# A change to a kernel

A Trainium2 kernel in raw Bass. Each change is traced through the code before it is run; then its result is given, and at the end why.

## The inputs

The reference program's inputs, by name, type and shape:

~~~text
x: float32 [16, 64, 256]
ctx_2048: float32 [16, 64, 256]
L0_xattn_wq: float32 [256, 256]
L0_xattn_bq: float32 [256]
L0_xattn_wkv: float32 [512, 256]
L0_xattn_bkv: float32 [512]
L0_xattn_wp: float32 [256, 256]
L0_xattn_bp: float32 [256]
L0_ffn_gate_weight: float32 [8, 256]
L0_ffn_gate_w: float32 [8, 176, 256]
L0_ffn_up_w: float32 [8, 176, 256]
L0_ffn_down_w: float32 [8, 256, 176]
L0_ffn_sh_gate_w: float32 [352, 256]
L0_ffn_sh_up_w: float32 [352, 256]
L0_ffn_sh_down_w: float32 [256, 352]
L1_xattn_Wq: float32 [256, 2048]
L1_xattn_Wk: float32 [256, 2048]
L1_xattn_Wv: float32 [256, 2048]
L1_xattn_Wo: float32 [2048, 256]
L1_ffn_W: float32 [256, 256]
L1_ffn_b: float32 [256]
L1_ffn_lora_A: float32 [8, 16, 256]
L1_ffn_lora_B: float32 [8, 256, 16]
L1_ffn_gate_w: float32 [8, 256]
L1_ffn_gate_b: float32 [8]
L2_xattn_Wh: float32 [2, 128, 128]
L2_xattn_wg_w: float32 [256, 256]
L2_xattn_wo_w: float32 [256, 256]
L2_xattn_gn_gamma: float32 [256]
L2_xattn_gn_beta: float32 [256]
L2_ffn_Wg: float32 [256, 8]
L2_ffn_W1: float32 [8, 256, 704]
L2_ffn_W3: float32 [8, 256, 704]
L2_ffn_W2: float32 [8, 704, 256]
L3_ffn_W_q: float32 [256, 128]
L3_ffn_keys: float32 [2, 64, 64]
L3_ffn_down_embed: float32 [512, 256]
L3_ffn_up_embed: float32 [512, 256]
L3_ffn_gate_w: float32 [256, 1024]
L3_ffn_up_w: float32 [256, 1024]
L3_ffn_down_w: float32 [1024, 256]
~~~

## The kernel

This version passes the check below. Parts that the changes do not touch are left out, as marked.

~~~python
from contextlib import ExitStack, contextmanager
import concourse.bass as bass
import numpy as np
from concourse import mybir
F32 = mybir.dt.float32
I32 = mybir.dt.int32
U32 = mybir.dt.uint32
ALU = mybir.AluOpType
ACT = mybir.ActivationFunctionType
AX = mybir.AxisListType
P = 128
T = 1024
D = 256
KB = D // P
NT = T // P
SEQ = 64
SEQS = T // SEQ
LOADED = 16
# ... lines 19 to 22 left out
EXPERTS = 8
SLOTS = 2 * T // P + EXPERTS - 1
# ... lines 25 to 28 left out
class Chain:
    def __init__(self, eng, sem, passed):
        self.eng, self.sem, self.passed, self.base, self.n = eng, sem, passed, 0, 0
    def step(self, ins):
        ins.then_inc(self.sem, 1)
        self.n += 1
        self.eng.wait_ge(self.sem, self.base + self.n)
# ... lines 36 to 38 left out
    def wait(self):
        self.eng.wait_ge(self.sem, self.base + self.n)
    def step_fixed(self, ins):
        self.step(ins)
        self.apart()
    def apart(self):
        self.eng.sem_inc(self.passed, 1)
    @contextmanager
    def loop(self, trips, per):
        start = self.base + self.n
        with self.eng.Fori(0, trips) as i:
            self.base, self.n = i * per + start, 0
            yield i
            assert self.n == per, (self.n, per)
        self.base, self.n = start + trips * per, 0
class Core:
    def __init__(self, nc, ctx, dram):
# ... lines 56 to 65 stand in the diff
    def chain(self, eng, name):
        if name not in self.chains:
            self.chains[name] = Chain(eng, self.sem(name + "_own"), self.passed)
        return self.chains[name]
class Arena:
    def __init__(self, buf, width):
        self.buf, self.width, self.at = buf, width, 0
    def take(self, *dims, dt=F32, rows=P):
        n = int(np.prod(dims))
        assert self.at + n <= self.width, (self.at, n, self.width)
        ap = self.buf[0:rows, self.at:self.at + n]
        self.at += n
        if dt != F32:
            ap = ap.bitcast(dt)
        if len(dims) > 1:
            names = "abcde"[:len(dims)]
            ap = ap.rearrange(f"p ({' '.join(names)}) -> p {' '.join(names)}",
                              **{c: d for c, d in zip(names[1:], dims[1:])})
        return ap
def bc(ap, axis, n):
    shape = list(ap.shape)
    return ap.unsqueeze(axis).broadcast_to(shape[:axis] + [n] + shape[axis:])
def shared(nc, ctx, dram):
    k = Core(nc, ctx, dram)
    k.X = k.sb("X", [P, NT, D])
    k.CTXT = k.sb("CTXT", [P, KB, T])
    k.XNT = k.sb("XNT", [P, KB, T])
    k.xs = [k.sb(f"xs{p}", [P, D]) for p in (0, 1)]
    k.xT = [k.sb(f"xT{p}", [P, KB, P]) for p in (0, 1)]
    k.st = [k.sb(f"st{p}", [P, 6]) for p in (0, 1)]
    k.mv = [k.sb(f"mv{p}", [P, 2]) for p in (0, 1)]
    k.ve = [k.sb(f"ve{p}", [P, 1]) for p in (0, 1)]
    k.rstd = [k.sb(f"rstd{p}", [P, 1]) for p in (0, 1)]
    k.ident = k.sb("ident", [P, P])
    k.ones = k.sb("ones", [P, P])
    k.tri = k.sb("tri", [P, P])
    k.lower = k.sb("lower", [P, EXPERTS, EXPERTS])
# ... lines 103 to 108 stand in the diff
    k.late = k.sb("late", [P, 8800])
    k.x_tile = k.sem("x_tile")
    k.ctx_ld = k.sem("ctx_ld")
    k.const = k.sem("const")
    k.masks = k.sem("masks")
    k.passed = k.sem("passed")
    k.ln_var = k.sem("ln_var")
    k.ln_rstd = k.sem("ln_rstd")
    k.ln_out = k.sem("ln_out")
    k.xt_ps = k.sem("xt_ps")
    k.xt_sb = k.sem("xt_sb")
    k.z_ld = k.sem("z_ld")
    k.CONST = 12
    return k
def constants(k):
    def pool(e):
        e.memset(k.ident[:, :], 0.0).then_inc(k.const, 1)
        e.memset(k.ones[:, :], 1.0).then_inc(k.const, 1)
        e.memset(k.tri[:, :], 1.0).then_inc(k.const, 1)
        e.memset(k.lower[:, :, :], 1.0).then_inc(k.const, 1)
        e.memset(k.zeros[:, :], 0.0).then_inc(k.const, 1)
        e.memset(k.half[:, :], -0.5).then_inc(k.const, 1)
        e.iota(k.slot_no[:, :], pattern=[[1, SLOTS]], base=0, channel_multiplier=0,
               allow_small_or_imprecise_dtypes=True).then_inc(k.const, 1)
        e.wait_ge(k.const, 7)
        e.affine_select(out=k.ident[:, :], in_=k.ident[:, :], compare_op=ALU.not_equal, fill=1.0,
                        base=0, pattern=[[-1, P]], channel_multiplier=1).then_inc(k.const, 1)
        e.affine_select(out=k.tri[:, :], in_=k.tri[:, :], compare_op=ALU.is_ge, fill=0.0,
                        base=-1, pattern=[[1, P]], channel_multiplier=-1).then_inc(k.const, 1)
        e.affine_select(out=k.lower[:, :, :], in_=k.lower[:, :, :], compare_op=ALU.is_ge, fill=0.0,
                        base=-1, pattern=[[1, EXPERTS], [-1, EXPERTS]], channel_multiplier=0)\
# ... lines 140 to 145 stand in the diff
        e.wait_ge(k.const, k.CONST)
        e.wait_ge(k.ctx_ld, 16)
    def act(e):
# ... lines 149 to 154 stand in the diff
            .then_inc(k.z_ld, 16)
    return dict(sp=sp, pool=pool, pe=pe, act=act, dve=dve)
def ln_stats_dve(e, k, ch, t, p):
    ch.step_fixed(e.bn_stats(k.st[p][:, :], k.X[:, t, :]))
    ch.step(e.bn_aggr(k.mv[p][:, :], k.st[p][:, :]))
    e.tensor_scalar(k.ve[p][:, :], k.mv[p][:, 1:2], LN_EPS, None, ALU.add).then_inc(k.ln_var, 1)
def ln_rstd_pool(e, k, at, p):
    e.wait_ge(k.ln_var, at + 1)
    e.tensor_tensor(k.rstd[p][:, :], k.ve[p][:, :], k.half[:, :], ALU.pow).then_inc(k.ln_rstd, 1)
def ln_norm_dve(e, k, at, t, p):
    e.wait_ge(k.ln_rstd, at + 1)
    e.wait_ge(k.xt_ps, at + 1)
    return e.tensor_scalar(k.xs[p][:, :], k.X[:, t, :], k.mv[p][:, 0:1], k.rstd[p][:, 0:1],
                           ALU.subtract, ALU.mult)
def ln_pair_dve(e, k, ch, at0, i):
    for p in (0, 1):
        ln_stats_dve(e, k, ch, i * 2 + p, p)
    for p in (0, 1):
        ln_norm_dve(e, k, i * 2 + (at0 + p), i * 2 + p, p).then_inc(k.ln_out, 1)
def pairs_ahead(ch, per, normalise, body):
    with ch.loop(NT // 2 - 1, per) as i:
        body(i, lambda: normalise(i + 1))
    body(NT // 2 - 1, lambda: None)
def ln_tiles_dve(e, k, ch, at0, free=None, then=None):
    def stats(i):
        for p in (0, 1):
            ln_stats_dve(e, k, ch, i * 2 + p, p)
    def body(i, ahead):
        for p in (0, 1):
            if free:
                free(i, p)
            ln_norm_dve(e, k, i * 2 + (at0 + p), i * 2 + p, p).then_inc(k.ln_out, 1)
# ... lines 187 to 192 left out
def ln_turn_pe(e, k, at, p, b):
    e.wait_ge(k.ln_out, at + 1)
    e.wait_ge(k.xt_sb, at + 1)
    for kb in range(KB):
        ins = e.transpose(k.bank[:, b, kb * P:(kb + 1) * P], k.xs[p][:, kb * P:(kb + 1) * P],
                          k.ident[:, :])
    ins.then_inc(k.xt_ps, 1)
def ln_copy_act(e, k, at, dst, b):
    e.wait_ge(k.xt_ps, at + 1 + CREDIT)
    e.copy(dst, k.bank[:, b, 0:D].rearrange("p (k m) -> p k m", k=KB)).then_inc(k.xt_sb, 1)
def qdq_dve(e, ch, src, dst, s3):
    am, s, rs = s3[:, 0:1], s3[:, 1:2], s3[:, 2:3]
    ch.step(e.tensor_reduce(am, src, AX.X, ALU.max, apply_absolute_value=True))
    ch.step(e.tensor_scalar(s, am, 1.0 / 127.0, 1e-8, ALU.mult, ALU.max))
    ch.step(e.reciprocal(rs, s))
    ch.step(e.tensor_scalar(dst, src, rs, 127.0, ALU.mult, ALU.min))
    ch.step(e.tensor_scalar(dst, dst, -127.0, ROUND, ALU.max, ALU.add))
    return e.tensor_scalar(dst, dst, ROUND, s, ALU.subtract, ALU.mult)
QDQ_STEPS = 5
def mm(e, out, pairs, start=True, stop=True):
    for n, (a, b) in enumerate(pairs):
        ins = e.matmul(out, a, b, start=start and n == 0, stop=stop and n == len(pairs) - 1)
    return ins
def attention_qdq(k, l):
    H, HD = 16, 16
    HB = P // HD
    at0 = 8 * l
    done0 = LOADED + 8 * l
    A = Arena(k.arena_buf, 16200)
    W = Arena(k.early, 13200)
# ... lines 223 to 228 left out
    kbd = [A.take(KB, 2, HB, SEQ) for _ in (0, 1)]
    qT = [A.take(KB, P) for _ in (0, 1)]
    kT = [A.take(KB, P) for _ in (0, 1)]
    cd = [A.take(KB, 2, 2, SEQ) for _ in (0, 1)]
    vbd = [A.take(2, H // 2, 2, HD) for _ in (0, 1)]
    pr = [A.take(H, SEQ) for _ in (0, 1)]
    pT = [A.take(H // 2, P) for _ in (0, 1)]
    oT = [A.take(KB, P) for _ in (0, 1)]
    mx = [A.take(H) for _ in (0, 1)]
    sm = [A.take(H) for _ in (0, 1)]
    ri = [A.take(H) for _ in (0, 1)]
    os = [A.take(D) for _ in (0, 1)]
    tmp = [A.take(D) for _ in (0, 1)]
    s3 = [A.take(3) for _ in range(4)]
# ... lines 243 to 248 stand in the diff
        for dst, src in ((wn[0], g["wq"]), (wn[1], g["wp"]), (wk, g["wkT"]), (wv, g["wvT"]),
                         (bqk, g["bqk"]), (bv, g["bv"].partition_broadcast(P)),
                         (bp, g["bp"].partition_broadcast(P))):
            e.dma_start(dst, src).then_inc(S["w_ld"], 16)
    def pool(e):
        e.memset(mask, 1.0).then_inc(k.masks, 1)
        for p in (0, 1):
            e.memset(vbd[p], 0.0).then_inc(k.masks, 1)
        e.wait_ge(k.masks, masks0 + 3)
        e.affine_select(out=mask, in_=mask, compare_op=ALU.is_ge, fill=0.0, base=0,
                        pattern=[[-HD, HB], [0, SEQ]], channel_multiplier=1).then_inc(k.masks, 1)
        e.wait_ge(k.masks, masks0 + 4)
        e.affine_select(out=mask, in_=mask, compare_op=ALU.is_ge, fill=0.0, base=HD - 1,
                        pattern=[[HD, HB], [0, SEQ]], channel_multiplier=-1).then_inc(k.masks, 1)
        e.wait_ge(k.masks, masks0 + 5)
        with e.Fori(0, NT // 2) as i:
            for p in (0, 1):
                ln_rstd_pool(e, k, i * 2 + (at0 + p), p)
            for p in (0, 1):
                t = i * 2 + p
                e.wait_ge(S["v_ps"], i * 2 + (p + 1))
                for kb in range(KB):
                    ins = e.tensor_copy(
                        cd[p][:, kb], bc(k.CTXT[:, kb, bass.ds(t * P, P)]
                                         .rearrange("p (b m) -> p b m", b=2), 2, 2))
                ins.then_inc(S["cd"], 1)
            for p in (0, 1):
                e.wait_ge(S["k_sb"], i * 2 + (p + 1))
                for kb in range(KB):
                    for b in (0, 1):
                        ins = e.tensor_tensor(kbd[p][:, kb, b], bc(kT[p][:, kb, b * SEQ:(b + 1) * SEQ], 1, HB),
                                              mask, ALU.mult)
                ins.then_inc(S["kbd"], 1)
    def dve(e):
        ch = k.chain(e, "dve")
        def normalise(i):
            for p in (0, 1):
                ln_stats_dve(e, k, ch, i * 2 + p, p)
            for p in (0, 1):
                ch.step(ln_norm_dve(e, k, i * 2 + (at0 + p), i * 2 + p, p))
                qdq_dve(e, ch, k.xs[p][:, :], k.xs[p][:, :], s3[p]).then_inc(k.ln_out, 1)
        e.wait_ge(k.x_tile, done0)
# ... lines 291 to 295 left out
        def body(i, ahead):
            for p in (0, 1):
                e.wait_ge(S["v_ps"], i * 2 + (p + 1 + CREDIT))
# ... lines 299 to 305 left out
                ins.then_inc(S["v_sb"], 1)
            for p in (0, 1):
                e.wait_ge(S["s_ps"], i * 2 + (p + 1))
                s = k.bank[:, 4 * p + 2:4 * p + 4, :].rearrange("p b (h m) -> p (b h) m", m=SEQ)
                ch.step(e.tensor_reduce(mx[p], s, AX.X, ALU.max))
                e.tensor_tensor(pr[p], s, bc(mx[p], 2, SEQ), ALU.subtract).then_inc(S["d_sb"], 1)
            for p in (0, 1):
                e.wait_ge(S["p_sb"], i * 2 + (p + 1))
                ch.step(e.tensor_reduce(sm[p], pr[p], AX.X, ALU.add))
                e.reciprocal(ri[p], sm[p])
            for p in (0, 1):
                e.wait_ge(S["pt_ps"], i * 2 + (p + 1))
                e.tensor_copy(pT[p][:, 4:8], k.bank[:, 4 * p + 3, :].rearrange("p (h m) -> p h m", m=P))\
                    .then_inc(S["pt_dve"], 1)
            ahead()
            for p in (0, 1):
                e.wait_ge(S["o_ps"], i * 2 + (p + 1))
# ... lines 323 to 325 left out
                qdq_dve(e, ch, os[p], os[p], s3[p]).then_inc(S["o_sb"], 1)
            for p in (0, 1):
                t = i * 2 + p
                e.wait_ge(S["y_ps"], i * 2 + (p + 1))
                ch.step(e.tensor_tensor(tmp[p], k.bank[:, 4 * p, 0:D], bp, ALU.add))
                e.tensor_tensor(k.X[:, t, :], k.X[:, t, :], tmp[p], ALU.add).then_inc(k.x_tile, 1)
        pairs_ahead(ch, 2 * (2 + (1 + QDQ_STEPS) + 1 + 1 + (1 + QDQ_STEPS) + 1), normalise, body)
    def act(e):
# ... lines 334 to 336 left out
        with e.Fori(0, NT // 2) as i:
            for p in (0, 1):
                ln_copy_act(e, k, i * 2 + (at0 + p), k.xT[p][:, :, :], 4 * p)
            for p in (0, 1):
                e.wait_ge(S["qk_ps"], i * 2 + (p + 1))
                for dst, n, sem in ((kT[p], 2, "k_sb"), (qT[p], 0, "q_sb")):
# ... lines 343 to 346 left out
            for p in (0, 1):
                e.wait_ge(S["d_sb"], i * 2 + (p + 1))
                e.activation(pr[p], pr[p], ACT.Exp, scale=float(HD) ** -0.5).then_inc(S["p_sb"], 1)
            for p in (0, 1):
                e.wait_ge(S["pt_ps"], i * 2 + (p + 1))
                e.copy(pT[p][:, 0:4], k.bank[:, 4 * p + 2, :].rearrange("p (h m) -> p h m", m=P))\
                    .then_inc(S["pt_act"], 1)
            for p in (0, 1):
                e.wait_ge(S["ot_ps"], i * 2 + (p + 1))
                e.copy(oT[p], k.bank[:, 4 * p + 1, 0:D].rearrange("p (k m) -> p k m", k=KB))\
                    .then_inc(S["ot_sb"], 1)
    def pe(e):
        bank = k.bank
        e.sem_inc(S["v_ps"], CREDIT)
# ... lines 361 to 368 left out
        with e.Fori(0, NT // 2) as i:
            for p in (0, 1):
                e.wait_ge(k.x_tile, i * 2 + (done0 + p - 1))
                ln_turn_pe(e, k, i * 2 + (at0 + p), p, 4 * p)
            for p in (0, 1):
# ... lines 374 to 381 left out
                ins.then_inc(S["qk_ps"], 1)
                e.wait_ge(S["cd"], i * 2 + (p + 1))
# ... lines 384 to 386 left out
                ins.then_inc(S["v_ps"], 1)
            for p in (0, 1):
                e.wait_ge(S["q_sb"], i * 2 + (p + 1))
                e.wait_ge(S["kbd"], i * 2 + (p + 1))
# ... lines 391 to 395 left out
                ins.then_inc(S["s_ps"], 1)
            for p in (0, 1):
                e.wait_ge(S["p_sb"], i * 2 + (p + 1))
# ... lines 399 to 401 left out
                ins.then_inc(S["pt_ps"], 1)
            for p in (0, 1):
                e.wait_ge(S["pt_act"], i * 2 + (p + 1))
                e.wait_ge(S["pt_dve"], i * 2 + (p + 1))
                e.wait_ge(S["v_sb"], i * 2 + (p + 1))
# ... lines 407 to 411 left out
                ins.then_inc(S["o_ps"], 1)
            for p in (0, 1):
                e.wait_ge(S["o_sb"], i * 2 + (p + 1))
# ... lines 415 to 417 left out
                ins.then_inc(S["ot_ps"], 1)
            for p in (0, 1):
                e.wait_ge(S["ot_sb"], i * 2 + (p + 1))
                mm(e, bank[:, 4 * p, 0:D], [(oT[p][:, kb], wT[1][:, kb]) for kb in range(KB)])\
                    .then_inc(S["y_ps"], 1)
# ... lines 423 to 434 left out
def experts(k, l, F, chunk, sizes, wbuf, shared_expert, prefix):
    E = EXPERTS
    NC = F // chunk
    NB = len(sizes)
    at0, done0 = 8 * l, LOADED + 8 * l
    DEEP = 3
    full = [n for n, s in enumerate(sizes) if s == sizes[0]]
    A = Arena(k.arena_buf, 16200)
    XN = A.take(NT, D)
    W = Arena(wbuf, wbuf.shape[1])
# ... lines 445 to 469 left out
    S = {n: k.sem(f"{prefix}_" + n) for n in
         ("w_ld", "w0", "w1", "w2", "xn", "lg_ps", "lg_sb", "routed", "scat", "gu_ps", "hs",
          "h_sb", "ht_ps", "ht_act", "ht_dve", "xg", "xgt_ps", "xgt_sb", "y_ps", "y_sb",
          "y_st0", "y_st1", "y_st2", "ga0", "ga1")}
# ... lines 474 to 491 left out
    def after(r, p):
        return (r, p + 1) if p < DEEP - 1 else (r + 1, 0)
    def sp(e):
        if not shared_expert:
            e.wait_ge(k.x_tile, LOADED + 8 * min(l, 2))
# ... lines 497 to 503 left out
        def body(s, r, p, first, last):
            if not first:
                e.wait_ge(S["y_ps"], s)
            v = e.value_load(eid[0:1, bass.ds(s, 1)] if not isinstance(s, int) else eid[0:1, s:s + 1],
                             min_val=0, max_val=E - 1)
            e.dma_start(wgu[p], g[prefix + "_gu"][bass.ds(v, 1)].rearrange("e p k f -> p (e k) f")).then_inc(wsem[p], 16)
# ... lines 510 to 513 left out
            if nf < NB:
                e.dma_start(wd[p][0:sizes[-1], NB - 1],
                            g[prefix + "_d"][bass.ds(v, 1), nf * sizes[0]:F].rearrange("e p d -> p (e d)")).then_inc(wsem[p], 16)
# ... lines 517 to 521 left out
    def pool(e):
        e.sem_inc(S["xn"], CREDIT)
        with e.Fori(0, NT // 2) as i:
            for p in (0, 1):
                ln_rstd_pool(e, k, i * 2 + (at0 + p), p)
            for p in (0, 1):
                t = i * 2 + p
                e.wait_ge(k.ln_out, i * 2 + (at0 + p + 1))
                e.tensor_copy(XN[:, bass.ds(t, 1)].rearrange("p a d -> p (a d)"), k.xs[p][:, :]).then_inc(S["xn"], 1)
# ... lines 531 to 539 left out
        for t in range(NT):
            p = t % 2
            if t >= 2:
                e.wait_ge(k.x_tile, done0 + t - 1)
            for q in (0, 1):
                e.indirect_dma_start(ya[2 * p + q], None, yg_d,
                                     bass.IndirectOffsetOnAxis(ap=idx[:, q, t:t + 1], axis=0)).then_inc(gsem[p], 16)
    def dve(e):
        ch = k.chain(e, "dve")
        e.sem_inc(S["lg_sb"], CREDIT)
# ... lines 550 to 694 left out
        bank = k.bank
        e.sem_inc(S["y_ps"], CREDIT)
# ... lines 697 to 764 left out
def attention_wide(k, l):
    H, HD = 16, 128
    HALF = T // 2
    at0, done0 = 8 * l, LOADED + 8 * l
    A = Arena(k.arena_buf, 16200)
    W = Arena(k.late, 8800)
# ... lines 771 to 777 left out
    pT = A.take(NT, P)
    cT = A.take(T)
    mx, sm, ri = A.take(NT), A.take(NT), A.take(NT)
    S = {n: k.sem("a2_" + n) for n in
         ("w0", "w1", "o0", "o1", "s_ps", "d_sb", "p_sb", "pb", "qk_ps", "qk_sb", "v_ps", "v_sb", "pt_ps",
          "pt_act", "pt_dve", "wo_ps", "wo_sb", "c_ps", "c_sb")}
    wsem, osem = [S["w0"], S["w1"]], [S["o0"], S["o1"]]
    g = k.dram
    masks0 = k.count_masks(1)
    QK0, VB, TB, CB, SB_ = 0, 2, 2, 4, 6
# ... lines 788 to 813 left out
        ch = k.chain(e, "dve")
# ... lines 815 to 825 left out
            e.tensor_tensor(s_sb, s, bc(mx, 2, SEQ), ALU.subtract).then_inc(S["d_sb"], 1)
# ... lines 827 to 896 left out
    def pe(e):
        bank = k.bank
# ... lines 899 to 914 left out
        def scores(h, p):
            e.wait_ge(S["qk_sb"], h * 4 + (4 + 2))
            for t in range(NT):
                for b in (0, 1):
                    c = slice((2 * t + b) * SEQ, (2 * t + b + 1) * SEQ)
                    ins = e.matmul(bank[b * SEQ:(b + 1) * SEQ, SB_, t * SEQ:(t + 1) * SEQ], qT[p][:, c], kT[p][:, c],
                                   start=True, stop=True)
            ins.then_inc(S["s_ps"], 1)
        def turn_p(h):
# ... lines 924 to 927 left out
            ins.then_inc(S["pt_ps"], 1)
        def out_proj(h, p, half, last=False):
            e.wait_ge(osem[p], half * 16 + 16)
            e.wait_ge(S["c_sb"], h + 1)
            for j in range(4):
                if last and j >= 2:
                    e.wait_ge(k.x_tile, done0 + 2 * (j - 1))
# ... lines 935 to 941 left out
        def pv(h, p):
            e.wait_ge(S["pt_act"], h + 1)
            e.wait_ge(S["pt_dve"], h + 1)
# ... lines 945 to 948 left out
        def head(h, p, half, first=False, last=False):
            scores(h, p)
            if not last:
# ... lines 952 to 954 left out
                e.wait_ge(S["v_sb"], h + 2)
            turn_p(h)
            if not first:
                e.wait_ge(S["qk_sb"], h * 4 + (8 + 2 if not last else 4 + 2))
# ... lines 959 to 961 left out
        head(0, 0, 0, first=True)
# ... lines 963 to 968 left out
class Stages:
    def __init__(self, sem, *names):
        self.sem, self.names = sem, names
    def at(self, i, p, name):
# ... lines 973 to 975 left out
    def wait(self, e, i, p, name):
        e.wait_ge(self.sem, self.at(i, p, name))
def tiles(e):
    return e.Fori(0, NT // 2)
def lora_mixture(k, l):
    E, R = EXPERTS, 16
    at0, done0 = 8 * l, LOADED + 8 * l
    A = Arena(k.arena_buf, 16200)
    W = Arena(k.late[:, 2100:4100], 2000)
# ... lines 985 to 987 left out
    bias, gb = W.take(D), W.take(E)
    lg = [A.take(1, E) for _ in (0, 1)]
    ex = [A.take(1, E) for _ in (0, 1)]
# ... lines 991 to 995 left out
    tmp = [A.take(D) for _ in (0, 1)]
    ld = k.sem("l3_ld")
    pe_ = Stages(k.sem("l3_pe"), "xa", "turn", "y")
# ... lines 999 to 1001 left out
    def sp(e):
        for dst, src in ((ga, g["l3_ga"]), (wt, g["l3_w"]), (lb, g["l3_b"]),
                         (bias, g["l3_bias"].partition_broadcast(P)), (gb, g["l3_gb"].partition_broadcast(P))):
            e.dma_start(dst, src).then_inc(ld, 16)
# ... lines 1006 to 1009 left out
    def dve(e):
        ch = k.chain(e, "dve")
        e.wait_ge(ld, 16 * 5)
        def body(i, ahead):
# ... lines 1014 to 1028 left out
            for p in (0, 1):
# ... lines 1030 to 1032 left out
                e.tensor_tensor(k.X[:, t, :], k.X[:, t, :], tmp[p], ALU.add).then_inc(k.x_tile, 1)
        ln_pair_dve(e, k, ch, at0, 0)
        pairs_ahead(ch, 2 * (2 + 2 + RANK_STEPS + 4 + 1), lambda i: ln_pair_dve(e, k, ch, at0, i), body)
    def act(e):
        with tiles(e) as i:
# ... lines 1038 to 1042 left out
            for p in (0, 1):
                pe_.wait(e, i, p, "turn")
                act_.done(e.copy(xaT[p], k.bank[:, 4 * p + 3, 0:P]))
    def pe(e):
        bank = k.bank
        e.wait_ge(ld, 16 * 5)
        with tiles(e) as i:
            for p in (0, 1):
                e.wait_ge(k.x_tile, i * 2 + (done0 + p - 1))
# ... lines 1052 to 1063 left out
def retention(k, l):
    H, HD = 2, 128
    at0, done0 = 8 * l, LOADED + 8 * l
    A = Arena(k.arena_buf, 16200)
    W = Arena(k.late[:, 4100:6900], 2800)
# ... lines 1069 to 1080 left out
    ld = k.sem("r4_ld")
    masks0 = k.count_masks(1)
# ... lines 1083 to 1087 left out
    pe2 = Stages(k.sem("r4_pe2"), "o", "turn", "y")
# ... lines 1089 to 1091 left out
    SB_ = 3
    g = k.dram
    def sp(e):
        for dst, src in ((wh, g["r4_wh"]), (wg, g["r4_wg"]), (wo, g["r4_wo"]), (dn, g["r4_decay"]),
                         (gam, g["r4_gamma"].partition_broadcast(P)), (bet, g["r4_beta"].partition_broadcast(P))):
            e.dma_start(dst, src).then_inc(ld, 16)
    def pool(e):
        e.memset(abd, 0.0).then_inc(k.masks, 1)
        with tiles(e) as i:
            for p in (0, 1):
                ln_rstd_pool(e, k, i * 2 + (at0 + p), p)
            for p in (0, 1):
                t = i * 2 + p
                e.wait_ge(k.xt_ps, i * 2 + (at0 + p + 1 + CREDIT))
# ... lines 1106 to 1110 left out
    def dve(e):
        ch = k.chain(e, "dve")
        e.wait_ge(ld, 16 * 6)
# ... lines 1114 to 1131 left out
        e.wait_ge(k.masks, masks0 + 1)
        e.tensor_scalar(abd[0:64, :, 0], am[0:64], 1.0, None, ALU.max)
        e.tensor_scalar(abd[64:128, :, 1], am[64:128], 1.0, None, ALU.max).then_inc(one, 1)
        with ch.loop(NT // 2, 2 * (2 + 3)) as i:
# ... lines 1136 to 1148 left out
            for p in (0, 1):
                t = i * 2 + p
                pe2.wait(e, i, p, "y")
                e.tensor_tensor(k.X[:, t, :], k.X[:, t, :], k.bank[:, 4 * p + 2, 0:D], ALU.add)\
                    .then_inc(k.x_tile, 1)
    def act(e):
# ... lines 1155 to 1160 left out
        with tiles(e) as i:
            for p in (0, 1):
                pe2.wait(e, i, p, "turn")
                act2.done(e.copy(yT[p], k.bank[:, 4 * p + 1, 0:D].rearrange("p (k m) -> p k m", k=KB)))
    def pe(e):
        bank = k.bank
        e.wait_ge(ld, 16 * 6)
        S = bank[:, SB_, 0:H * SEQ]
# ... lines 1169 to 1197 left out
        def outs(i):
            for p in (0, 1):
                for h in range(H):
                    ins = e.matmul(bank[:, 4 * p, h * P:(h + 1) * P], abd[:, h].rearrange("p b s -> p (b s)"),
                                   V[:, bass.ds(i * 2 + p, 1), h * P:(h + 1) * P].rearrange("p a d -> p (a d)"),
                                   start=True, stop=True)
                pe2.done(ins)
        def project(i):
            for p in (0, 1):
                dve2.wait(e, i, p, "yn")
                for kb in range(KB):
                    ins = e.transpose(bank[:, 4 * p + 1, kb * P:(kb + 1) * P], yn[p][:, kb * P:(kb + 1) * P],
                                      k.ident[:, :])
                pe2.done(ins)
            for p in (0, 1):
                act2.wait(e, i, p, "yT")
                e.wait_ge(k.x_tile, i * 2 + (done0 + p - 1))
                pe2.done(mm(e, bank[:, 4 * p + 2, 0:D], [(yT[p][:, kb], wo[:, kb]) for kb in range(KB)]))
        outs(0)
        with e.Fori(0, NT // 2 - 1) as i:
            project(i)
            outs(i + 1)
        project(NT // 2 - 1)
    return dict(sp=sp, pool=pool, dve=dve, act=act, pe=pe)
def decay_masks(heads, n):
    gam = np.float32(1.0) - np.float32(2.0) ** (np.float32(-5.0) - np.arange(heads, dtype=np.float32))
    idx = np.arange(n, dtype=np.float32)
    expo = idx[None, :] - idx[:, None]
    d = np.where(expo[None] <= 0, gam[:, None, None].astype(np.float64) ** expo[None], 0.0)
    d = d / np.sqrt(d.sum(axis=-1))[:, None, :]
# ... lines 1228 to 1400 stand in the diff
    K, TOP, NE = PEER_KEYS, PEER_TOP, PEER_EXPERTS
    RD = 64
    IB, EB = I // P, NE // P
    POOLED = 3
    MINE = TOP - POOLED
    at0, done0 = 8 * l, LOADED + 8 * l
    A = Arena(k.arena_buf, 16200)
    W = Arena(k.early, 13200)
    wq = W.take(KB, P)
    keys = W.take(2, K)
    wgu = W.take(KB, 4, 512)
    de, ue, dn = W.take(KB, NE), W.take(EB, D), W.take(IB, D)
    XP = k.CTXT.ap().rearrange("p k t -> p (k t)").rearrange("p (u d) -> p u d", d=D)
    qT = A.take(T)
    rs = A.take(2, NT // 2, 2 * K)
# ... lines 1416 to 1423 left out
    sm, ri = [[A.take(1) for _ in (0, 1)] for _ in range(2)]
# ... lines 1425 to 1432 left out
    names = ("ld", "xd", "xp", "q_ps", "q_sb", "r_sb", "xt", "f_ps", "silu", "h", "t_ps", "t_act",
             "t_dve", "o_ps", "top", "exp", "ix", "wp", "st")
    S = {n: k.sem("p7_" + n) for n in names}
    g = k.dram
    masks0 = k.count_masks(2)
    OUT = 7
    def rows(j, h):
        return g["out"].rearrange("(j p h) d -> j h p d", p=P, h=2)[bass.ds(j, 1), h].rearrange("j p d -> p (j d)")
    def sp(e):
        e.wait_ge(k.x_tile, LOADED + 8 * min(l, 6))
        for dst, src in ((wq, g["p7_q"]), (keys, g["p7_keys"]), (wgu, g["p7_gu"]), (de, g["p7_de"]),
                         (ue, g["p7_ue"]), (dn, g["p7_dn"])):
            e.dma_start(dst, src).then_inc(S["ld"], 16)
        e.wait_ge(k.x_tile, LOADED + 8 * l)
        e.dma_start(g["xd"].rearrange("(t p) d -> p t d", p=P), k.X[:, :, :]).then_inc(S["xd"], 16)
# ... lines 1448 to 1450 left out
        with tiles(e) as i:
            for p in (0, 1):
                u = i * 2 + p
                e.wait_ge(k.x_tile, u + (done0 + 1))
                e.dma_start(rows(i, p), XP[:, bass.ds(u, 1)].rearrange("p u d -> p (u d)")).then_inc(S["st"], 16)
        e.wait_ge(S["st"], 16 * NT)
    def pool(e):
        e.iota(iota64, pattern=[[1, TOP * TOP]], base=0, channel_multiplier=0, allow_small_or_imprecise_dtypes=True)\
            .then_inc(k.masks, 1)
        e.iota(iota512, pattern=[[1, NE]], base=0, channel_multiplier=0, allow_small_or_imprecise_dtypes=True)\
            .then_inc(k.masks, 1)
        e.wait_ge(k.masks, masks0 + 2)
# ... lines 1463 to 1465 left out
        def tile_x(u, p, first=False):
# ... lines 1467 to 1473 left out
        ch = Chain(e, S["wp"], k.passed)
# ... lines 1475 to 1495 left out
    def dve(e):
        ch = k.chain(e, "dve")
# ... lines 1498 to 1501 left out
        e.sem_inc(S["r_sb"], 1)
        e.wait_ge(k.masks, masks0 + 2)
        e.wait_ge(S["xp"], 16)
        def route(j, p):
# ... lines 1506 to 1516 left out
            e.tensor_scalar(neg[p], m8[p][:, 0:1], -1.0, None, ALU.mult).then_inc(S["top"], 1)
# ... lines 1518 to 1539 left out
        def product(u, p, c):
            e.wait_ge(S["silu"], u * 3 + (c + 1))
            if c < 2:
                e.tensor_tensor(hs[p][:, c], hs[p][:, c], k.bank[:, 2 * c + 1, :], ALU.mult).then_inc(S["h"], 1)
            else:
# ... lines 1545 to 1547 left out
                e.tensor_tensor(hs[p][:, c], hs[p][:, c], wd[p], ALU.mult).then_inc(S["h"], 1)
        def turned(u, p, c):
            e.wait_ge(S["t_ps"], u * 3 + (c + 1))
            e.tensor_copy(hT[p][:, c], k.bank[:, 5 + c % 2, :].rearrange("p (b m) -> p b m", m=P))\
                .then_inc(S["t_dve"], 1)
        def add(u):
            e.wait_ge(S["o_ps"], u + 1)
            x = XP[:, bass.ds(u, 1)].rearrange("p u d -> p (u d)")
            e.tensor_tensor(x, x, k.bank[:, OUT, 0:D], ALU.add).then_inc(k.x_tile, 1)
# ... lines 1557 to 1584 left out
    def act(e):
# ... lines 1586 to 1589 left out
        for n in (0, 1):
            e.wait_ge(S["q_ps"], n + 1)
            e.copy(qT[:, 512 * n:512 * n + 512], k.bank[:, n, :]).then_inc(S["q_sb"], 1)
        def exp(u, p):
            e.wait_ge(S["top"], u + 1)
            e.activation(w8[p], m8[p], ACT.Exp, bias=neg[p], accum_out=sm[p]).then_inc(S["exp"], 1)
# ... lines 1596 to 1598 left out
        def turned(u, p):
            e.wait_ge(S["t_ps"], u * 3 + 2)
            e.copy(hT[p][:, 1], k.bank[:, 6, :].rearrange("p (b m) -> p b m", m=P)).then_inc(S["t_act"], 1)
# ... lines 1602 to 1618 left out
    def pe(e):
        bank = k.bank
# ... lines 1621 to 1623 left out
        e.wait_ge(S["ld"], 16 * 6)
# ... lines 1625 to 1628 left out
        e.wait_ge(S["q_sb"], 2)
        for u in range(NT):
            r = slice(RD * (u % 2), RD * (u % 2) + RD)
            for side in (0, 1):
                at = u // 2 * 2 * K + side * K
# ... lines 1634 to 1650 left out
        def turn(u, p, c, first=False):
            e.wait_ge(S["h"], u * 3 + (c + 1))
            if c == 0:
                if not first:
                    e.wait_ge(S["t_dve"], u * 2)
            elif c == 1:
                if not first:
                    e.wait_ge(S["t_act"], u)
            else:
                e.wait_ge(S["t_dve"], u * 2 + 1)
            for b in range(4):
                ins = e.transpose(bank[:, 5 + c % 2, b * P:(b + 1) * P], hs[p][:, c, b * P:(b + 1) * P], k.ident[:, :])
            ins.then_inc(S["t_ps"], 1)
        def down(u, p, first=False):
            e.wait_ge(S["t_act"], u + 1)
            e.wait_ge(S["t_dve"], u * 2 + 2)
            if not first:
                e.wait_ge(k.x_tile, u + done0)
            mm(e, bank[:, OUT, 0:D], [(hT[p][:, b // 4, b % 4], dn[:, b] if b < IB else ue[:, b - IB])
                                      for b in range(IB + EB)]).then_inc(S["o_ps"], 1)
        for c in range(3):
            front(0, 0, c)
        def unit(u, p, first=False):
# ... lines 1674 to 1725 left out
def program(nc, dram, out, which=range(LAYERS)):
    with ExitStack() as ctx:
        dram = dict(dram, xg=nc.dram_tensor("xg", (SLOTS * P, D), F32, kind="Internal").ap(),
# ... lines 1729 to 1762 left out
def laid_out(a):
# ... lines 1764 to 1767 left out
    ctx = a["ctx_2048"].reshape(T, D)
# ... lines 1769 to 1775 left out
def kernel(**inputs):
# ... lines 1777 to 1780 left out
    arrays, dram = {}, {}
    for name, v in laid_out(a).items():
        arrays[name] = np.ascontiguousarray(v)
        dram[name] = nc.dram_tensor(name, v.shape, mybir.dt.from_np(v.dtype), kind="ExternalInput").ap()
# ... lines 1785 to 1788 left out
~~~

## The check

Each version is built for the chip and then run in the instruction-level simulator with its race detector on. The run must end, and the outputs must be finite and agree with the reference within bounds. A version can fail by a data race, a semaphore race, a deadlock, NaN or inf, wrong values, a read of memory that it has not written, or a refusal by the build. The simulator fills memory that was never written with NaN and refuses most reads of bytes that still belong to an earlier tile.

## Change 1, to the kernel above

~~~diff
--- before.py
+++ after.py
@@ -56,10 +56,16 @@
         self.nc, self.ctx, self.dram = nc, ctx, dram
         self.masks_made = 0
         self.chains = {}
+        self.spare = []
     def sb(self, name, shape, dt=F32):
         return self.ctx.enter_context(self.nc.sbuf_tensor(name, shape, dt))
     def sem(self, name):
         return self.ctx.enter_context(self.nc.semaphore(name))
+    def give_back(self, sems, count):
+        self.spare += [(s, count) for s in sems]
+    def again(self, names):
+        taken = {n: self.spare.pop() for n in names}
+        return {n: s for n, (s, _) in taken.items()}, {n: at for n, (_, at) in taken.items()}
     def count_masks(self, n):
         self.masks_made += n
         return self.masks_made - n
@@ -103,6 +109,11 @@
     k.slot_no = k.sb("slot_no", [P, SLOTS])
     k.zeros = k.sb("zeros", [P, D])
     k.half = k.sb("half", [P, 1])
+    k.strip8 = k.sb("strip8", [P, 4])
+    k.strip1 = k.sb("strip1", [P, 4])
+    k.col8 = k.sb("col8", [P, 4, 32])
+    k.strips = k.sb("strips", [P, 2, 4, 4])
+    k.strip_ok = k.sem("strip_ok")
     k.bank = k.ctx.enter_context(nc.psum_tensor("bank", [P, 8, 512], F32))
     k.arena_buf = k.sb("arena", [P, 16200])
     k.early = k.sb("early", [P, 13200])
@@ -140,6 +151,21 @@
             .then_inc(k.const, 1)
         e.wait_ge(k.const, 10)
         e.sem_inc(k.const, 2)
+        e.memset(k.strips[:, 0], 1.0)
+        e.memset(k.strips[:, 1], 0.0)
+        e.memset(k.col8[:, :, :], 1.0).then_inc(k.strip_ok, 1)
+        e.wait_ge(k.strip_ok, 1)
+        e.affine_select(out=k.strips[:, 0], in_=k.strips[:, 0], compare_op=ALU.is_ge, fill=0.0, base=0,
+                        pattern=[[-32, 4], [-8, 4]], channel_multiplier=1)
+        e.affine_select(out=k.strips[:, 1], in_=k.strips[:, 1], compare_op=ALU.not_equal, fill=1.0, base=0,
+                        pattern=[[-32, 4], [-1, 4]], channel_multiplier=1)
+        e.affine_select(out=k.col8[:, :, :], in_=k.col8[:, :, :], compare_op=ALU.is_ge, fill=0.0, base=0,
+                        pattern=[[-8, 4], [1, 32]], channel_multiplier=0).then_inc(k.strip_ok, 1)
+        e.wait_ge(k.strip_ok, 2)
+        e.affine_select(out=k.strips[:, 0], in_=k.strips[:, 0], compare_op=ALU.is_ge, fill=0.0, base=7,
+                        pattern=[[32, 4], [8, 4]], channel_multiplier=-1)
+        e.affine_select(out=k.col8[:, :, :], in_=k.col8[:, :, :], compare_op=ALU.is_ge, fill=0.0, base=7,
+                        pattern=[[8, 4], [-1, 32]], channel_multiplier=0).then_inc(k.strip_ok, 1)
         e.wait_ge(k.ctx_ld, 16)
     def pe(e):
         e.sem_inc(k.xt_ps, CREDIT)
@@ -149,6 +175,11 @@
         e.sem_inc(k.xt_sb, CREDIT)
     def dve(e):
         e.wait_ge(k.const, k.CONST)
+        e.wait_ge(k.strip_ok, 3)
+        e.tensor_reduce(k.strip8[:, :], k.strips[:, 0].rearrange("p r j -> p j r"), AX.X, ALU.add)
+        e.tensor_reduce(k.strip1[:, :], k.strips[:, 1].rearrange("p r j -> p j r"), AX.X, ALU.add)\
+            .then_inc(k.strip_ok, 1)
+        e.wait_ge(k.strip_ok, 4)
     def sp(e):
         e.wait_ge(k.const, k.CONST)
         e.dma_start(k.dram["xg"].rearrange("(s p) d -> p s d", p=P), bc(k.zeros[:, :], 1, SLOTS))\
@@ -243,6 +274,8 @@
     S = {n: k.sem("a0_" + n) for n in
          ("w_ld", "w_dq", "w_ps", "w_sb", "cd", "qk_ps", "v_ps", "q_sb", "k_sb", "v_sb", "kbd",
           "s_ps", "d_sb", "p_sb", "pt_ps", "pt_act", "pt_dve", "o_ps", "o_sb", "ot_ps", "ot_sb", "y_ps")}
+    k.give_back([S[n] for n in ("cd", "qk_ps", "q_sb", "k_sb", "v_sb", "kbd", "s_ps", "d_sb", "p_sb", "pt_ps",
+                                "pt_act", "pt_dve", "o_ps", "o_sb", "ot_ps", "ot_sb", "y_ps")], NT)
     g = k.dram
     masks0 = k.count_masks(5)
     def sp(e):
@@ -1228,173 +1261,215 @@
     return d.astype(np.float32).transpose(2, 0, 1)
 def feature_attention(k, l):
     G = 8
+    J = 4
+    R = 32
+    RG = P // R
     GT = P // G
-    masks0 = k.count_masks(6)
-    N = 2 * GT
-    R = 32
-    AHEAD = 3
+    UNITS = 4
+    NU = UNITS * NT
+    AHEAD = UNITS + 1
+    TB, SBK, VB, MB = 0, 4, 6, 7
+    A_, B_ = 0, 1
     at0, done0 = 8 * l, LOADED + 8 * l
+    masks0 = k.count_masks(2)
     A = Arena(k.arena_buf, 16200)
     cr = k.late[:, 0:NT * D].rearrange("p (t d) -> p t d", d=D)
-    m16 = A.take(GT)
-    m32 = A.take(R // G, R)
-    cm = A.take(GT, D)
+    xm = [A.take(J, D) for _ in (0, 1)]
+    cm = [A.take(J, D) for _ in (0, 1)]
+    nm = [A.take(2, P) for _ in (0, 1)]
+    nmm = [A.take(J, D) for _ in (0, 1)]
     cv = [A.take(KB, GT, R) for _ in (0, 1)]
-    nm = [A.take(2) for _ in range(4)]
-    sm = [A.take(2) for _ in range(4)]
-    ri = [A.take(2) for _ in range(4)]
-    pr = [A.take(2, D) for _ in range(4)]
-    pT = [A.take(2, D) for _ in (0, 1)]
-    ld, cm_ok, cv_ok, s_ps, mx, ex, rs, pn, pt_ps, pt_sb, y_ps = \
-        [k.sem("f6_" + n) for n in ("ld", "cm", "cv", "s_ps", "mx", "ex", "rs", "pn", "pt_ps", "pt_sb", "y_ps")]
+    pt = [A.take(RG, 2, D) for _ in (0, 1)]
+    rec, tmp = A.take(D), A.take(D)
+    names = ("ld", "cm", "xm", "cv", "s_ps", "mx", "nt_ps", "nm", "t_ps", "ex", "v_ps", "v_sb")
+    S, start = k.again(names)
+    def after(e, name, n):
+        e.wait_ge(S[name], start[name] + n)
+    def halves(u):
+        return u // UNITS, u % UNITS // 2, u % 2
+    def strips(pair):
+        return (0, 1) if pair == A_ else (2, 3)
     def sp(e):
         e.wait_ge(k.x_tile, LOADED + 8 * min(l, 4))
-        e.dma_start(cr, k.dram["ctx"].rearrange("(t p) d -> p t d", p=P)).then_inc(ld, 16)
+        e.dma_start(cr, k.dram["ctx"].rearrange("(t p) d -> p t d", p=P)).then_inc(S["ld"], 16)
     def pool(e):
-        e.memset(m16, float(G) ** -0.5).then_inc(k.masks, 1)
-        e.memset(m32, 1.0).then_inc(k.masks, 1)
-        e.wait_ge(k.masks, masks0 + 2)
-        e.affine_select(out=m16, in_=m16, compare_op=ALU.is_ge, fill=0.0, base=0,
-                        pattern=[[-G, GT]], channel_multiplier=1).then_inc(k.masks, 1)
-        e.affine_select(out=m32, in_=m32, compare_op=ALU.is_ge, fill=0.0, base=0,
-                        pattern=[[-G, R // G], [1, R]], channel_multiplier=0).then_inc(k.masks, 1)
-        e.wait_ge(k.masks, masks0 + 4)
-        e.affine_select(out=m16, in_=m16, compare_op=ALU.is_ge, fill=0.0, base=G - 1,
-                        pattern=[[G, GT]], channel_multiplier=-1).then_inc(k.masks, 1)
-        e.affine_select(out=m32, in_=m32, compare_op=ALU.is_ge, fill=0.0, base=G - 1,
-                        pattern=[[G, R // G], [-1, R]], channel_multiplier=0).then_inc(k.masks, 1)
-        e.wait_ge(k.masks, masks0 + 6)
-        def spread(t, p, g):
-            e.tensor_tensor(cv[p][:, :, g], k.CTXT[:, :, bass.ds(t * P + g * G // R * R, R)],
-                            bc(m32[:, g % (R // G)], 1, KB), ALU.mult).then_inc(cv_ok, 1)
+        def keys(t):
+            if t >= 2:
+                after(e, "s_ps", 2 * UNITS * (t - 1))
+            e.tensor_tensor(cm[t % 2], bc(cr[:, t], 1, J), bc(k.strip8[:, :], 2, D), ALU.mult).then_inc(S["cm"], 1)
+        def queries(t):
+            e.wait_ge(k.ln_out, at0 + t + 1)
+            if t >= 2:
+                after(e, "t_ps", 2 * UNITS * (t - 1))
+            e.tensor_tensor(xm[t % 2], bc(k.xs[t % 2][:, :], 1, J), bc(k.strip8[:, :], 2, D), ALU.mult)\
+                .then_inc(S["xm"], 1)
+        def values(t):
+            if t >= 2:
+                after(e, "v_ps", UNITS * (t - 1))
+            for kb in range(KB):
+                ins = e.tensor_tensor(
+                    cv[t % 2][:, kb].rearrange("p (r j) c -> p r j c", j=J),
+                    bc(k.CTXT[:, kb, t * P:(t + 1) * P].rearrange("p (r c) -> p r c", c=R), 2, J),
+                    bc(k.col8[:, :, :], 1, RG), ALU.mult)
+            ins.then_inc(S["cv"], 1)
+        for p in (0, 1):
+            e.memset(nm[p], 0.0).then_inc(k.masks, 1)
+        after(e, "ld", 16)
+        keys(0)
         ln_rstd_pool(e, k, at0, 0)
-        for g in range(GT):
-            spread(0, 0, g)
-        def pair(i, last):
-            for n in range(N):
-                e.wait_ge(rs, i * N + (n + 1))
-                e.tensor_tensor(pr[n % 4], pr[n % 4], bc(ri[n % 4], 2, D), ALU.mult).then_inc(pn, 1)
-                if not (last and n >= GT):
-                    spread(i * 2 + (n + GT) // GT, (n // GT + 1) % 2, n % GT)
-                if n == 2:
-                    ln_rstd_pool(e, k, i * 2 + (at0 + 1), 1)
-                if n == GT + 2 and not last:
-                    ln_rstd_pool(e, k, i * 2 + (at0 + 2), 0)
-        with e.Fori(0, NT // 2 - 1) as i:
-            pair(i, False)
-        pair(NT // 2 - 1, True)
+        keys(1)
+        ln_rstd_pool(e, k, at0 + 1, 1)
+        for t in (0, 1):
+            queries(t)
+            values(t)
+        for t in range(2, NT):
+            keys(t)
+            ln_rstd_pool(e, k, at0 + t, t % 2)
+            queries(t)
+            values(t)
     def dve(e):
         ch = k.chain(e, "dve")
-        def top(i, n):
-            e.wait_ge(s_ps, i * N + (n + 1))
-            e.tensor_reduce(nm[n % 4], k.bank[:, n % 4, :].rearrange("p (b d) -> p b d", d=D), AX.X, ALU.max,
-                            negate=True).then_inc(mx, 1)
-        def invert(i, n):
-            e.wait_ge(ex, i * N + (n + 2))
-            e.reciprocal(ri[n % 4], sm[n % 4]).then_inc(rs, 1)
-        def turned(i, n):
-            e.wait_ge(pt_ps, i * N + (n + 1))
-            e.tensor_copy(pT[n % 2], k.bank[:, 4 + n % 2, :].rearrange("p (n m) -> p n m", n=2)).then_inc(pt_sb, 1)
-        def add(i, p):
-            e.wait_ge(y_ps, i * 2 + (p + 1))
-            x = k.X[:, bass.ds(i * 2 + p, 1)].rearrange("p a d -> p (a d)")
-            e.tensor_tensor(x, x, k.bank[:, 6 + p, 0:D], ALU.add).then_inc(k.x_tile, 1)
-        ln_stats_dve(e, k, ch, 0, 0)
-        ln_norm_dve(e, k, at0, 0, 0).then_inc(k.ln_out, 1)
-        for n in range(AHEAD):
-            top(0, n)
-        invert(0, 0)
-        def pair(i, last):
-            for n in range(N):
-                if not last or n + 1 < N:
-                    invert(i, n + 1)
-                if not last or n + AHEAD < N:
-                    top(i, n + AHEAD)
-                turned(i, n)
-                if n == 2:
-                    ln_stats_dve(e, k, ch, i * 2 + 1, 1)
-                if n == 4:
-                    ln_norm_dve(e, k, i * 2 + (at0 + 1), i * 2 + 1, 1).then_inc(k.ln_out, 1)
-                if not last and n == GT + 2:
-                    ln_stats_dve(e, k, ch, i * 2 + 2, 0)
-                if not last and n == GT + 4:
-                    ln_norm_dve(e, k, i * 2 + (at0 + 2), i * 2 + 2, 0).then_inc(k.ln_out, 1)
-                if n == GT + 1:
-                    add(i, 0)
-            add(i, 1)
-        with ch.loop(NT // 2 - 1, 4) as i:
-            pair(i, False)
-        pair(NT // 2 - 1, True)
+        def norm(t):
+            if t >= 2:
+                after(e, "s_ps", 2 * UNITS * (t - 1))
+                after(e, "xm", t - 1)
+            ln_norm_dve(e, k, at0 + t, t, t % 2).then_inc(k.ln_out, 1)
+        def top(u, pair):
+            t, b, jp = halves(u)
+            if t >= 2 and u % UNITS == 0 and pair == A_:
+                after(e, "nt_ps", t - 1)
+            after(e, "s_ps", 2 * u + pair + 1)
+            r0 = strips(pair)[0]
+            e.tensor_reduce(nm[t % 2][:, b].rearrange("p (r c) -> p r c", c=R)[:, r0:r0 + 2, 2 * jp:2 * jp + 2],
+                            k.bank[:, SBK:SBK + 2, :].rearrange("p r (j n) -> p r j n", j=2), AX.X, ALU.max,
+                            negate=True).then_inc(S["mx"], 1)
+        def final(t):
+            after(e, "v_ps", UNITS * (t + 1))
+            ch.step(e.reciprocal(rec, k.bank[:, VB, D:2 * D]))
+            ins = e.tensor_tensor(tmp, k.bank[:, VB, 0:D], rec, ALU.mult)
+            ins.then_inc(S["v_sb"], 1)
+            after(e, "v_sb", t + 1)
+            e.tensor_tensor(k.X[:, t, :], k.X[:, t, :], tmp, ALU.add).then_inc(k.x_tile, 1)
+        e.wait_ge(k.masks, masks0 + 2)
+        for t in (0, 1):
+            ln_stats_dve(e, k, ch, t, t)
+            norm(t)
+        for u in range(AHEAD):
+            for pair in (A_, B_):
+                top(u, pair)
+        for u in range(NU):
+            t = u // UNITS
+            if u % UNITS == 1 and t + 2 < NT:
+                ln_stats_dve(e, k, ch, t + 2, t % 2)
+            if u + AHEAD < NU:
+                top(u + AHEAD, A_)
+                top(u + AHEAD, B_)
+            if u % UNITS == 1 and t + 2 < NT:
+                norm(t + 2)
+            if u % UNITS == 0 and t > 0:
+                final(t - 1)
+        final(NT - 1)
     def act(e):
         e.sem_inc(k.xt_sb, NT)
-        e.sem_inc(ex, 1)
-        e.wait_ge(ld, 16)
-        e.wait_ge(k.masks, masks0 + 6)
-        def spread(t, g):
-            e.activation(cm[:, g], cr[:, bass.ds(t, 1)].rearrange("p a d -> p (a d)"), ACT.Identity,
-                         scale=m16[:, g:g + 1]).then_inc(cm_ok, 1)
-        for g in range(GT):
-            spread(0, g)
-        def pair(i, last):
-            for n in range(N):
-                e.wait_ge(mx, i * N + (n + 1))
-                for b in (0, 1):
-                    ins = e.activation(pr[n % 4][:, b], k.bank[:, n % 4, b * D:(b + 1) * D], ACT.Exp,
-                                       bias=nm[n % 4][:, b:b + 1], accum_out=sm[n % 4][:, b:b + 1])
-                ins.then_inc(ex, 1)
-                if not (last and n >= GT):
-                    spread(i * 2 + (n + GT) // GT, n % GT)
-        with e.Fori(0, NT // 2 - 1) as i:
-            pair(i, False)
-        pair(NT // 2 - 1, True)
+        def maxima(t):
+            after(e, "nt_ps", t + 1)
+            if t >= 2:
+                after(e, "t_ps", 2 * UNITS * (t - 1))
+            for j in range(J):
+                ins = e.activation(nmm[t % 2][:, j], k.bank[:, MB, 0:D], ACT.Identity, scale=k.strip1[:, j:j + 1])
+            ins.then_inc(S["nm"], 1)
+        def exps(u):
+            for n, pair in enumerate((B_, A_)):
+                after(e, "t_ps", 2 * u + n + 1)
+                if u >= 2 and n == 0:
+                    after(e, "v_ps", u - 1)
+                r = slice(strips(pair)[0], strips(pair)[1] + 1)
+                e.activation(pt[u % 2][:, r].rearrange("p r j n -> p r (j n)"), k.bank[:, r, :], ACT.Exp,
+                             scale=float(G) ** -0.5).then_inc(S["ex"], 1)
+        maxima(0)
+        for u in range(NU):
+            if u % UNITS == UNITS - 1 and u + 1 < NU:
+                maxima(u // UNITS + 1)
+            exps(u)
     def pe(e):
         bank = k.bank
-        def scores(i, n, first=False):
-            p, g = n // GT % 2, n % GT
-            if g == 0:
-                e.wait_ge(k.ln_out, i * 2 + (at0 + n // GT + 1))
-            e.wait_ge(cm_ok, i * N + (n + 1))
-            if not first:
-                e.wait_ge(ex, i * N + (n - 2))
+        def scores(u, pair):
+            t, b, jp = halves(u)
+            if u % UNITS == 0 and pair == A_:
+                e.wait_ge(k.ln_out, at0 + t + 1)
+                after(e, "cm", t + 1)
+            if 2 * u + pair > 0:
+                after(e, "mx", 2 * u + pair)
+            for n, r in enumerate(strips(pair)):
+                q = slice(r * R, (r + 1) * R)
+                ins = e.matmul(bank[:, SBK + n, :], k.xs[t % 2][q, b * P:(b + 1) * P],
+                               cm[t % 2][q, 2 * jp:2 * jp + 2].rearrange("p j n -> p (j n)"), start=True, stop=True)
+            ins.then_inc(S["s_ps"], 1)
+        def turned(u, pair):
+            t, nb, jp = halves(u)
+            if u % UNITS == 0 and pair == B_:
+                after(e, "xm", t + 1)
+            if u > 0:
+                after(e, "ex", 2 * u - (1 if pair == B_ else 0))
+            for r in strips(pair):
+                q = slice(r * R, (r + 1) * R)
+                e.matmul(bank[:, TB + r, :], cr[q, t, nb * P:(nb + 1) * P],
+                         xm[t % 2][q, 2 * jp:2 * jp + 2].rearrange("p j n -> p (j n)"), start=True, stop=False)
+        def less(u, pair):
+            t, nb, jp = halves(u)
+            if u % UNITS == 0 and pair == B_:
+                after(e, "nm", t + 1)
+            for r in strips(pair):
+                q = slice(r * R, r * R + J)
+                ins = e.matmul(bank[:, TB + r, :], k.ones[q, :],
+                               nmm[t % 2][q, 2 * jp:2 * jp + 2].rearrange("p j n -> p (j n)"), start=False, stop=True)
+            ins.then_inc(S["t_ps"], 1)
+        def turn_maxima(t):
+            after(e, "mx", 2 * UNITS * (t + 1))
+            if t > 0:
+                after(e, "nm", t)
             for b in (0, 1):
-                ins = e.matmul(bank[:, n % 4, b * D:(b + 1) * D], k.xs[p][:, b * P:(b + 1) * P], cm[:, g],
-                               start=True, stop=True)
-            ins.then_inc(s_ps, 1)
-            if g == GT - 1:
-                e.wait_ge(s_ps, i * N + (n + 1))
-                e.sem_inc(k.xt_ps, 1)
-        def turn(i, n):
-            e.wait_ge(pn, i * N + (n + 1))
-            for c in (0, 1):
-                for b in (0, 1):
-                    ins = e.transpose(bank[:, 4 + n % 2, (2 * c + b) * P:(2 * c + b + 1) * P],
-                                      pr[n % 4][:, b, c * P:(c + 1) * P], k.ident[:, :])
-            ins.then_inc(pt_ps, 1)
-        def values(i, n):
-            p, g = n // GT, n % GT
-            if g == 0:
-                e.wait_ge(k.x_tile, i * 2 + (done0 + p - 1))
-            e.wait_ge(cv_ok, i * N + (n + 1))
-            e.wait_ge(pt_sb, i * N + (n + 1))
-            r = g * G // R * R
-            for c in (0, 1):
-                ins = e.matmul(bank[r:r + R, 6 + p, 0:D], cv[p][:, c, g], pT[n % 2][:, c],
-                               start=g * G % R == 0 and c == 0, stop=(g + 1) * G % R == 0 and c == 1)
-            if g == GT - 1:
-                ins.then_inc(y_ps, 1)
-        for n in range(AHEAD):
-            scores(0, n, first=True)
-        def pair(i, last):
-            for n in range(N):
-                if not last or n + AHEAD < N:
-                    scores(i, n + AHEAD)
-                turn(i, n)
-                if n > 0:
-                    values(i, n - 1)
-            values(i, N - 1)
-        with e.Fori(0, NT // 2 - 1) as i:
-            pair(i, False)
-        pair(NT // 2 - 1, True)
+                ins = e.transpose(bank[:, MB, b * P:(b + 1) * P], nm[t % 2][:, b, :], k.ident[:, :])
+            ins.then_inc(S["nt_ps"], 1)
+        def values(u):
+            t, nb, jp = halves(u)
+            first, last = u % UNITS == 0, u % UNITS == UNITS - 1
+            after(e, "ex", 2 * u + 2)
+            if first:
+                after(e, "cv", t + 1)
+                if t > 0:
+                    after(e, "v_sb", t)
+            for jj in (0, 1):
+                j = 2 * jp + jj
+                for r in range(RG):
+                    e.matmul(bank[r * R:(r + 1) * R, VB, 0:D], cv[t % 2][:, nb, r * J + j], pt[u % 2][:, r, jj],
+                             start=first and jj == 0, stop=last and jj == 1, skip_group_check=True)
+                for r in range(RG):
+                    ins = e.matmul(bank[r * R:(r + 1) * R, VB, D:2 * D], k.col8[:, j], pt[u % 2][:, r, jj],
+                                   start=False, stop=last and jj == 1, skip_group_check=True)
+            ins.then_inc(S["v_ps"], 1)
+        e.sem_inc(k.xt_ps, NT)
+        after(e, "ld", 16)
+        for u in range(AHEAD):
+            for pair in (A_, B_):
+                scores(u, pair)
+            if u == UNITS - 1:
+                turn_maxima(0)
+        for u in range(NU):
+            more = u + AHEAD < NU
+            if u % UNITS == UNITS - 1 and u + 1 < NU:
+                turn_maxima(u // UNITS + 1)
+            if more:
+                scores(u + AHEAD, A_)
+            turned(u, B_)
+            turned(u, A_)
+            less(u, B_)
+            less(u, A_)
+            if more:
+                scores(u + AHEAD, B_)
+            if u > 0:
+                values(u - 1)
+        values(NU - 1)
     return dict(sp=sp, pool=pool, dve=dve, act=act, pe=pe)
 def peer_mlp(k, l):
     I = 1024
~~~

### Trace

1. Hunks in order.
- `Core`: adds `spare`, `give_back`, `again`, which reuse semaphores with a start count.
- `shared`: new SBUF `strip8`, `strip1` [128,4], `col8` [128,4,32], `strips` [128,2,4,4]; semaphore `strip_ok`.
- `constants.pool`: three memsets, five `affine_select`, three increments of `strip_ok`.
- `constants.dve`: two reduces into `strip8`, `strip1`; fourth increment.
- `attention_qdq`: 17 semaphores handed back with count NT = 8.
- `feature_attention`: rewritten. Buffers `xm`, `cm`, `nm`, `nmm`, `cv`, `pt`, `rec`, `tmp`; banks TB 0-3, SBK 4-5, VB 6, MB 7; 12 reused semaphores; 32 units, AHEAD 5. The old masks `m16`, `m32`, the per-tile `xt_ps` increments and the wait on `k.x_tile` before `values` are gone.

2. Reused semaphores. `again` pops 12 from the end: ld=y_ps, cm=ot_sb, and so on to v_sb=kbd. The printed increments of these occur once per p over 4 trips, so they end at 8, matching `start`. Credits are shown only for `v_ps` of layer 0, which is not handed back. Whether layers are separated by a barrier is in lines left out. The sp DMA waits `k.x_tile >= LOADED + 8*min(l,4)`, later than layer 0's end (24), so `ld` goes from 8 to 24 and `after(e,"ld",16)` waits for 24.

3. Constants on Pool. `memset(k.strips[:, 0])` and `memset(k.strips[:, 1])` carry no increment; the third memset does, followed by `wait_ge(k.strip_ok, 1)`. The Trainium skill, GPSIMD Engine Reference, states per-core order and completion on all eight cores, and each core keeps its own partitions, so the last increment covers the earlier two. Rounds two and three follow the same pattern with values 2 and 3. Masks: `strips[:,0]` keeps p-32r-8j in 0..7; `strips[:,1]` is 1 where p = 32r+j; `col8` keeps c-8j in 0..7. DVE waits for 3, and the two reduces write different tensors. Pool readers of `strip8` in this layer sit behind `ld`, which follows DVE's later `x_tile` increments.

4. Arena, in words per partition: xm 2048, cm 2048, nm 512, nmm 2048, cv 2·2·16·32 = 2048, pt 2·2048 = 4096, rec and tmp 512. Total 13312 ≤ 16200. New fixed tensors add 16+16+512+128 = 672 bytes; the full SBUF total cannot be formed from the printed lines.

5. Row tiles and banks. In `scores`, strips r0 and r0+1 write banks 4 and 5. The next pair, with other row tiles, writes the same banks, after `after(e,"mx",2*u+pair)`. PE order gives s_ps numbers 2u+pair+1, so that wait is the `top` of the previous pair, which itself waited for completion. In `turned` and `less`, strip r always writes bank r. `k.ones[q,:]` and `nmm[q]` start at partition 32r with 4 rows. In `values`, outputs start at partitions 0, 32, 64, 96 with 32 columns each, a legal column tiling.

6. Banks 0-3 against ACT. The `ex` order is B then A: ex 2u+1 reads banks 2-3, ex 2u+2 reads banks 0-1. `turned(u,B_)` waits ex ≥ 2u-1 and `turned(u,A_)` ex ≥ 2u; for u=1 these are 1 and 2, for u=31 61 and 62. Both match the reads of unit u-1. `exps` waits t_ps 2u+n+1, set by `less` in the same B, A order. Overwrite of `pt[u%2]` waits v_ps ≥ u-1, the `values(u-2)` read.

7. Bank 7. `turn_maxima(t)` waits mx ≥ 8(t+1) and nm ≥ t; `maxima(t)` waits nt_ps ≥ t+1 and, for slot reuse, t_ps ≥ 8(t-1). `nm` is zeroed by Pool under `masks0 + 2`, which DVE awaits before any `top`. `top` rewrites `nm[t%2]` after nt_ps ≥ t-1. The transpose puts column 32r+j on partition 32r+j, which `strip1[:, j]` selects.

8. Could the look-ahead deadlock? At PE u=3, `turn_maxima(1)` needs mx 16, which is top(7,B). DVE issues that at its u=2, needing scores(7,B) from PE u=2. DVE u=1 `norm(2)` needs s_ps 8 and xm 1, both early. PE u=3 `scores(8,A)` needs ln_out at0+3 (DVE u=1) and cm 3 (`keys(2)`, s_ps 8). Pool `queries(2)` needs t_ps 8 from PE u=3; `values(2)` needs v_ps 4 from PE u=4, whose `turned(4,B)` needs xm 2 and ex 7. DVE u=4 runs top(9), then `final(0)` on v_ps 4; PE reaches `values(3)` after scores(9,B), which waits on top(9,A). PE u=5 scores(10,B) waits top(10,A), issued after `final(0)`, already satisfiable. At u=7, `scores(12,A)` needs `keys(3)`, behind `values(2)`, met at u=4. The tail has `more` false from u=27. No cycle appears.

9. `xs[t%2]` reuse. `norm(t)` waits s_ps 8(t-1) and xm t-1, covering PE and Pool reads of tile t-2; `turned` reads `cr` and `xm`, not `xs`. `xt_ps` and `xt_sb` each gain 8, as before. `mv` is rewritten by stats(t+2) at u=4t+1 after `norm(t)` read it; DVE waited on later s_ps values that follow ln_out.

10. Bank 6 accumulation. For u=0, jj=0, four `start=True` matmuls clear the bits of bank 6 per quadrant. The denominator matmuls, `start=False` on columns 256-511, then find clear bits and overwrite. The Trainium skill, PSUM page, gives this idiom for groups in disjoint columns. Later units add to both. Reuse for tile t waits v_sb ≥ t, the read by `final(t-1)`; the reciprocal read finished earlier through `ch.step`.

11. `final` on DVE, write-after-read. Next tile's reciprocal overwrites `rec` after `after(e,"v_sb",t+1)` confirmed the multiply. `tmp` is rewritten by final(t+1) after the add of tile t read it; between them lie `ch.step` waits on later DVE instructions in a strict FIFO, including the reciprocal's own step. `X[:,t]` was read by stats and `norm(t)` long before, behind ln_out.

12. Values. Scores: sum over the 8 rows of group (r,j) of xs[p,m]·cr[p,n], max over all 256 n, m split by b. `turned` gives the transpose, rows n from half nb, columns m in 0..255. `less` adds -max[m] from `nmm` laid out (b, m). Exp scales the difference by 8^-0.5, equal to the old scaling folded into `m16`. `cv[:,nb,r*4+j]` is CTXT masked by `col8[j]`, giving output partition 32r+c for c in group j; the denominator uses the same mask, so every row gets a sum of at least about 1. Unit order covers nb 0,1 and j 0..3.

13. Weighing. No printed line yields a certain fault. Unseen items are the layer boundary, the SBUF total, and the handling of `skip_group_check` and of a DMA increment on a non-zero semaphore. The riskiest new access is the `start=False` denominator in bank 6, closed by the preceding `start=first and jj == 0` matmuls in each quadrant and by `after(e,"v_sb",t)`. The forecast is a pass.

Verdict before the run: it passes the check (chance of passing: 62 in 100).

### Result

The version passed the check. It also gave the right result on a Trainium2 chip.

## Why change 1 passed

A near version deadlocked:

~~~text
DeadlockException: Deadlock detected!
simulate(): machine quiescent with 47 timeline(s) still parked — deadlock:
  core 0 I-1024: parked on SemWait { wait: SyncWait { sync_type: semaphore, id: 108, ant_name: Some("ln_out"), wait_mode: sem_ge_imm, wait_value: Some(51), wait_reg: None }, receive_overhead_ns: 8 }
  core 0 I-3116: parked on SemWait { wait: SyncWait { sync_type: semaphore, id: 109, ant_name: Some("xt_ps"), wait_mode: sem_ge_imm, wait_value: Some(51), wait_reg: None }, receive_overhead_ns: 7 }
[cut]
~~~

From that version to this one:

~~~diff
--- before.py
+++ after.py
@@ -1449,4 +1449,5 @@
                                    start=False, stop=last and jj == 1, skip_group_check=True)
             ins.then_inc(S["v_ps"], 1)
+        e.sem_inc(k.xt_ps, NT)
         after(e, "ld", 16)
         for u in range(AHEAD):
@@ -1470,5 +1471,4 @@
                 values(u - 1)
         values(NU - 1)
-        e.sem_inc(k.xt_ps, NT)
     return dict(sp=sp, pool=pool, dve=dve, act=act, pe=pe)
 def peer_mlp(k, l):
~~~

The most fragile place is a wait that the new code does not print: `norm(t)` calls `ln_norm_dve`, which runs `e.wait_ge(k.xt_ps, at + 1)`. The rewrite dropped PE's per-tile increments of `xt_ps` and pays all 8 with one `e.sem_inc(k.xt_ps, NT)`. The rule comes from the code: that increment must not sit behind PE work that needs `norm(2)` or a later `norm`. Here it precedes every PE wait of the layer, so all `xt_ps` waits, up to `at0 + 8`, can be met. Reuse of `xs` is then guarded by `after(e, "s_ps", 2 * UNITS * (t - 1))` and `after(e, "xm", t - 1)`.

The near version put the increment after `values(NU - 1)`. With l = 6 (inferred from the old prefix `f6_`), `at0` is 48 and `norm(2)` waits for `xt_ps` 51, the value on which I-3116 is parked. That tiles 0 and 1 got through implies `CREDIT` = 2; its definition is not printed. I-1024 waits for `ln_out` 51, which `norm(2)` would post. By the code it is Pool's `queries(2)`; PE's `scores(8, A_)` waits for the same value but is not reached. PE stops at u = 2 in `scores(7, B_)`, which waits for the 15th `mx` increment of the layer. That increment comes from `top(7, A_)`, which DVE issues only after `norm(2)`, so PE never reaches the `xt_ps` increment. The near version on a chip: not run.

The trace in hindsight. Step 8 decided the forecast but was incomplete: "`norm(2)` needs s_ps 8 and xm 1" omits the `xt_ps` and `ln_rstd` waits (51 each) inside `ln_norm_dve`. Step 9's "each gain 8, as before" checked the total and not the position of the increment; the deadlocked version has the same total. The line that keeps the kernel alive was never named, and step 13 picked bank 6 as the riskiest access. Step 2 rested on left-out lines for the layer boundary. The simulator and chip runs settle, for these inputs, the SBUF total, `skip_group_check` and the DMA increment on a semaphore starting at 8.

To carry over. When a rewrite replaces per-tile increments of a shared semaphore by one lump `sem_inc`, open the unchanged helpers that wait on it and check where the lump stands in its engine's stream. A correct total does not show that the increment comes before the waits that depend on it.
